# A change to a kernel

A Trainium2 kernel in raw Bass. Each change is traced through the code before it is run; then its result is given, and at the end why.

## The kernel

This version passes the check below. Parts that the changes do not touch are left out, as marked.

~~~python
from contextlib import ExitStack
import numpy as np
import concourse.bass as bass
from concourse import mybir
F32 = mybir.dt.float32
F16 = mybir.dt.float16
BF16 = mybir.dt.bfloat16
I32 = mybir.dt.int32
U32 = mybir.dt.uint32
ALU = mybir.AluOpType
ACT = mybir.ActivationFunctionType
AX = mybir.AxisListType
P = 128
S = 128
D = 256
KB = D // P
HEADS = 16
DK = D // HEADS
PAIR = 2
QB = HEADS // 2
EXP = 8
HID = 1024
HB = HID // P
EPS = 1e-5
LN_X, CTX_X, W_X, QK_X, Y_X, H_X = 10, 6, 8, 6, 6, 6
PARTS = 3
# ... lines 27 to 30 left out
def p2(e):
    return float(2.0 ** e)
class Unit:
    def __init__(self, base, off):
        self.base, self.off = base, off
        self.slot, self.slot4 = off % 2, off % 4
        self.static = isinstance(base, int)
        self.no = base * LOOP + off
        self.turn = base * (LOOP // 2) + off // 2
    def back(self, lag):
        return Unit(self.base, self.off - lag)
    def of(self, buffers):
        return buffers[self.no % len(buffers)]
class Sig:
    def __init__(self, sem, per=1):
        self.sem, self.per = sem, per
    def wait(self, eng, unit, k=None):
        k = self.per if k is None else k
        v = unit.no * self.per + k
        if unit.static and v <= 0:
            return
        eng.wait_ge(self.sem, v)
# ... lines 53 to 55 left out
    def inc(self, dma, unit):
        dma.then_inc(self.sems[unit.slot], 16)
    def wait(self, eng, unit):
        if unit.static and unit.no < 0:
            return
        eng.wait_ge(self.sems[unit.slot], (unit.turn + 1) * (16 * self.n))
def settle(eng, ticks):
    eng.sem_inc(ticks, 1)
def run_steps(eng, tasks, count, depth):
    for s in range(count + depth):
        for lag, task in tasks:
            if 0 <= s - lag < count:
                task(Unit(0, s - lag))
# ... lines 69 to 71 left out
        self.at = {u[0]: i for i, u in enumerate(users)}
    def wait(self, eng, name, unit):
        n = self.at[name]
        step = unit.off + self.users[n][1]
        for m in range(n - 1, n - 1 - 8 * len(self.users), -1):
            _, lag, freed, k = self.users[m % len(self.users)]
            before = Unit(unit.base, step + m // len(self.users) - lag)
            if unit.static and not 0 <= before.off < self.count:
                continue
            freed.wait(eng, before, k)
            return
class Kit:
    def __init__(self, nc, ctx, stage, whole=None):
        self.nc, self.ctx, self.stage, self.whole, self.sems = nc, ctx, stage, whole or self, []
    def sb(self, name, shape, dt):
        return self.ctx.enter_context(self.nc.sbuf_tensor(f"{self.stage}_{name}", shape, dt))
    def ps(self, name, banks=1):
        return self.ctx.enter_context(self.nc.psum_tensor(f"{self.stage}_{name}", [P, 512 * banks], F32))
    def sem(self, name):
        self.whole.sems.append(self.nc.alloc_semaphore(name=f"{self.stage}_{name}"))
        return self.whole.sems[-1]
# ... lines 93 to 95 left out
    def sig(self, name, per=1):
        return Sig(self.sem(name), per)
    def dsig(self, name, n=1):
        return DmaSig([self.sem(f"{name}_a"), self.sem(f"{name}_b")], n)
# ... lines 100 to 103 left out
def together(nc, *programs):
    with nc.Block() as block:
        for name in ("sync", "tensor", "scalar", "vector", "gpsimd"):
            def run(eng, parts=[p[name] for p in programs if name in p]):
                for part in parts:
                    part(eng)
            {"sync": block.sync, "tensor": block.tensor, "scalar": block.scalar, "vector": block.vector,
             "gpsimd": block.gpsimd}[name](run)
# ... lines 112 to 115 left out
    c["ones6"] = k.sb("ones6", [P, D], F16)
# ... lines 117 to 131 left out
def weight_buffers(k, mats, rows):
    out = {}
    for name, w, tr in mats:
        n_out, n_in = w.shape if tr else w.shape[::-1]
        out[name] = tuple(k.sb(f"{name}_{x}", [P, n_in // P, n_out], F16) for x in ("hi", "lo"))
    for name, b in rows:
        out[name] = k.sb(f"{name}_rows", [P, b.shape[0] * b.shape[1]], F16)
    return out
# ... lines 140 to 144 left out
        hi, lo = out[name]
        raw = kk.sb(f"{name}_raw", [P, r // P, n], F32)
# ... lines 147 to 158 left out
        raw, parts = kk.sb(f"{name}_rawrow", [r, n], F32), kk.sb(f"{name}_parts", [r, 2, n], F16)
# ... lines 160 to 162 left out
    s_ld, s_t, s_hi, s_lo, s_row, s_clear = (kk.sem(f"prep_{x}") for x in ("ld", "t", "hi", "lo", "row", "clear"))
    def jobs():
        for n, (blocks, hi, lo) in enumerate(turned):
            yield bank[n % 2][:, 0:len(blocks) * P], hi, lo, n + 1
        for src, hi, lo in plain + biases:
# ... lines 168 to 170 left out
        for to, src in loads:
# ... lines 172 to 189 left out
        for n, (blocks, hi, lo) in enumerate(turned):
# ... lines 191 to 195 left out
    def scalar(act):
        act.wait_ge(s_ld, 16 * len(loads))
        for src, hi, lo, t in jobs():
            if t:
                act.wait_ge(s_t, t)
            act.activation(hi, src, ACT.Copy, scale=p2(W_X)).then_inc(s_hi, 1)
    def vector(v):
        v.wait_ge(s_ld, 16 * len(loads))
        for n, (src, hi, lo, t) in enumerate(jobs()):
# ... lines 205 to 208 left out
def output_bias(kk, w, io, ready):
    column, given = kk.sb("bv_column", [P, KB, 1], F32), kk.sb("bo_rows", [P, D], F32)
    wide = kk.sb("bv_wide", [P, KB, P], F32)
    hi, lo = kk.sb("bv_hi", [P, KB, P], F16), kk.sb("bv_lo", [P, KB, P], F16)
    bank = kk.ps("bv_ps")
    s_ld, s_v, s_pe = (kk.sem(f"bv_{x}") for x in ("ld", "v", "pe"))
# ... lines 215 to 218 left out
    def tensor(pe):
        s_lo, count = ready
# ... lines 221 to 238 left out
class Norm:
# ... lines 240 to 265 left out
    def rstd(self, g, u):
# ... lines 267 to 270 left out
        g.tensor_scalar(self.ve[s][:, :], self.mv[s][:, :, 1], EPS, p2(-2 * LN_X), ALU.add,
                        ALU.mult).then_inc(self.s_ve.sem, 1)
# ... lines 273 to 280 left out
        g.tensor_tensor(self.rs[s][:, :], self.rv[s][:, :], self.valid[:, :], ALU.mult).then_inc(self.s_rs.sem, 1)
    def shift(self, g, u):
        s = u.slot
        g.tensor_scalar(self.nm[s][:, :], self.mv[s][:, :, 0], -1.0, None, ALU.mult).then_inc(self.s_nm.sem, 1)
# ... lines 285 to 287 left out
        g.tensor_tensor(self.nb[s][:, :], self.nm[s][:, :], self.rs[s][:, :], ALU.mult).then_inc(self.s_nb.sem, 1)
    def apply_act(self, act, u, x):
        s = u.slot
        self.s_nb.wait(act, u)
        for a in range(PAIR):
            act.activation(self.xn[s][:, a, :], x[:, a, :], ACT.Identity, bias=self.nb[s][:, a:a + 1],
                           scale=self.rs[s][:, a:a + 1]).then_inc(self.s_xn.sem, 1)
    def split_rows(self, g, u, to, s_high, done):
# ... lines 296 to 298 left out
        g.tensor_copy(to[:, :, 0, :], self.xn[s][:, :, :]).then_inc(s_high.sem, 1)
        s_high.wait(g, u)
        settle(g, self.ticks_g)
        g.tensor_tensor(to[:, :, 1, :], self.xn[s][:, :, :], to[:, :, 0, :], ALU.subtract).then_inc(done.sem, 1)
    def apply(self, g, u, x):
# ... lines 304 to 306 left out
        for a in range(PAIR):
            g.tensor_scalar(self.xn[s][:, a, :], x[:, a, :], self.mv[s][:, a, 0:1],
                            self.rs[s][:, a:a + 1], ALU.subtract, ALU.mult).then_inc(self.s_xn.sem, 1)
# ... lines 310 to 315 left out
def slot_of(buffers, u):
    return buffers[u.slot if len(buffers) == 2 else u.slot4]
def rows_out(sp, dst, rows):
    return sp.dma_start(dst.rearrange("(a s) n -> s a n", a=PAIR), rows.rearrange("p a w d -> p a (w d)"))
def columns_in(sp, to, src):
# ... lines 321 to 327 stand in the diff
    NX = 10
    HB2 = 2 * CH
    exp_scale = p2(-2 * QK_X) * (DK ** -0.5 if first else D ** -0.5)
    x_in, x_out, h_out = (io["x"], io["x1"], io["h"]) if first else (io["x2"], io["x3"], io["h3"])
    with ExitStack() as ctx:
        k = Kit(nc, ctx, f"{k0.stage}_loop", k0.whole)
# ... lines 334 to 352 left out
        x1 = two("x1", [P, PAIR, D], F32)
# ... lines 354 to 358 left out
        qkd = [nc.dram_tensor(f"qk_scratch{int(first)}{i}", (4, D, PAIR * S), F16, kind="Internal").ap() for i in range(2)]
        md = [nc.dram_tensor(f"max_scratch{int(first)}{i}", (PARTS * HEADS, PAIR * S), F16, kind="Internal").ap()
# ... lines 361 to 370 left out
        d_x, d_c, d_xt = k.dsig("d_x"), k.dsig("d_c"), k.dsig("d_xt")
# ... lines 372 to 375 left out
        g = lambda name, per=1: k.sig(name, per)
        s_tx, s_tc, s_xh, s_xl, s_ch, s_cl = g("s_tx"), g("s_tc"), g("s_xh"), g("s_xl"), g("s_ch"), g("s_cl")
        s_q, s_k, s_v, s_qh, s_ql, s_kh, s_kl, s_ve = (g(n) for n in "s_q s_k s_v s_qh s_ql s_kh s_kl s_vev".split())
        s_s, s_mx, s_st, s_e, s_av = (g(n, NP) for n in "s_s s_mx s_st s_e s_av".split())
        s_ye, s_yt, s_rec, s_yn = (g(n, PAIR) for n in "s_ye s_yt s_rec s_yn".split())
        s_m3, s_mt, s_mte = g("s_m3", 6), g("s_mt"), g("s_mte")
# ... lines 382 to 388 stand in the diff
            shared = (("t_1", "t_x", "y0", "t_max"), ("y1", "v", "t_y", "t_c"), ("o", "gate", "q", "k"))
        else:
            plan = [(6, "y1"), (7, "o"), (6, "t_y"), (5, "y0"), (3, "t_max"), (0, "q")]
            shared = ((), ("y1", "o", "y0"), ("t_y", "t_max", "q"))
        read = {"y0": (s_yn, 1), "y1": (s_yn, 2), "t_y": (s_yl, 1), "o": (s_x1, 1), "t_max": (s_mte, 1),
# ... lines 394 to 403 left out
        def half(hh, j):
# ... lines 405 to 408 left out
        with nc.Block() as block:
            @block.sync
            def _(sp):
                def load_x(u):
                    ln0.s_xn.wait(sp, u.back(2))
                    s_x1.wait(sp, u.back(NX))
                    d_x.inc(sp.dma_start(u.of(xin)[:, :, :], xv[u.no]), u)
                def load_xT(u):
                    s_q.wait(sp, u.back(2))
                    d_xt.inc(columns_in(sp, xT[u.slot][:, :, :, :], io["xn"][u.no]), u)
# ... lines 419 to 424 stand in the diff
                def store_x1(u):
                    s_x1.wait(sp, u)
                    d_x1.inc(sp.dma_start(x1v[u.no], x1[u.slot][:, :, :]), u)
                def store_h(u):
                    if not first:
# ... lines 430 to 452 left out
                def stack(u, done, dst, parts):
                    for hh in range(2):
                        for i, part in enumerate(parts):
                            src = part.rearrange("(b h d) n -> h d b n", h=2, d=DK)[hh]
# ... lines 457 to 463 left out
                def stack_k(u):
                    if u.static and u.no < len(kS):
                        sp.wait_ge(s_fill, len(m3) + 2 * (u.no + 1))
# ... lines 467 to 478 left out
                def place_max(u):
                    d_m.wait(sp, u)
                    for hh in range(2):
                        src = md[u.slot].rearrange("(i h b) n -> h i b n", i=PARTS, h=2)[hh]
                        at = 64 * hh + 3 * DK
                        d_mp.inc(sp.dma_start(qS[u.slot4][at:at + PARTS, :, :], src), u)
                if first:
                    tasks = [(0, load_x), (0, load_c), (8, store_x1), (4, store_max), (2, store_k), (2, stack_q),
                             (4, place_max), (2, stack_k), (4, store_ct), (9, store_h), (1, store_q)]
# ... lines 488 to 494 stand in the diff
                    d_h.wait(sp, last)
                    if first:
                        d_ct.wait(sp, last)
                if first:
                    sp.wait_ge(s_idx, 1)
                    sp.dma_start(idx_d, i8[0:n_seq, 0:2]).then_inc(s_idxd, 16)
                    sp.wait_ge(s_idxd, 16)
            @block.gpsimd
            def _(p):
# ... lines 504 to 514 left out
                def maxima(u):
# ... lines 516 to 519 left out
                    part = [m3[s][:, :, 16 * i:16 * i + 16] for i in range(PARTS)]
# ... lines 521 to 546 left out
                def bias_x(u):
# ... lines 548 to 550 left out
                    p.tensor_tensor(x, x, w["bo_b"][:, :].unsqueeze(1).to_broadcast([P, PAIR, D]),
                                    ALU.add).then_inc(s_xb.sem, 1)
# ... lines 553 to 558 left out
                if first:
                    tasks = [(9, rstd1), (2, norm0), (3, bias_x), (4, maxima)]
                else:
                    tasks = [(9, rstd1), (10, rows1), (4, maxima), (4, ctx_as_v)]
                run_steps(p, tasks, units, DEPTH)
            @block.tensor
            def _(pe):
# ... lines 566 to 609 left out
                def kk(u):
# ... lines 611 to 633 left out
                    def go(u):
                        s_mx.wait(pe, u, n)
                        for hh in range(2):
                            pe.matmul(score_bank[:, hh * 512:(hh + 1) * 512], c["identb"][:, :], w["mask"][:, :], start=True,
                                      stop=False, skip_group_check=True)
# ... lines 639 to 661 left out
                    def go(u):
                        s_e.wait(pe, u, n)
                        for hh in range(2):
                            pe.matmul(score_t_bank[:, hh * 512:(hh + 1) * 512], c["identb"][:, :], w["maskT"][:, :],
                                      start=True, stop=False, skip_group_check=True)
# ... lines 667 to 686 left out
                    def go(u):
                        s_ye.wait(pe, u, a + 1)
                        free(f"y{a}", u)
                        for ch in range(CHUNKS):
                            at = slice(ch * P, (ch + 1) * P)
                            m = pe.transpose(ring[f"y{a}"][:, at], yE[u.slot][:, a, at], ident)
                        m.then_inc(s_yt.sem, 1)
# ... lines 694 to 735 left out
            def _(act):
                def hi_part(done, src, dst, after, freed, scale):
                    def go(u):
                        after.wait(act, u)
                        for f, ago in freed:
                            f.wait(act, u.back(ago))
                        act.activation(slot_of(dst, u)[:, 0, :, :], v4(src), ACT.Copy, scale=scale).then_inc(done.sem, 1)
# ... lines 743 to 769 left out
                    def go(u):
                        s_st.wait(act, u, n + 1)
                        s_av.wait(act, u, n - 1)
                        act.activation(pt[n % 2][:, :, :], score_t_bank[:, :].rearrange("p (j n) -> p j n", j=HB2),
                                       ACT.Exp, scale=exp_scale).then_inc(s_e.sem, 1)
                    return go
                def copy_y(a):
                    def go(u):
                        s_av.wait(act, u, 2 * (a + 1))
                        s_yt.wait(act, u.back(2), a + 1)
                        act.activation(yE[u.slot][:, a, :], av_bank[:, :], ACT.Copy).then_inc(s_ye.sem, 1)
# ... lines 781 to 789 left out
                if first:
                    tasks = [(2, hi_k), (4, copy_max), (5, expo(1)), (9, hi_h), (5, copy_y(0)), (5, expo(2)),
                             (2, copy_v), (8, norm1), (1, hi_x), (6, hi_y), (9, copy_gate), (5, expo(3)), (1, hi_q),
                             (5, copy_y(1)), (4, expo(0)), (0, hi_c)]
                else:
                    tasks = [(8, hi_y), (7, expo(3)), (10, norm1), (5, copy_max), (6, expo(0)), (7, copy_y(1)),
# ... lines 796 to 798 left out
            def _(v):
# ... lines 800 to 802 left out
                    def go(u):
                        after.wait(v, u)
                        for f, ago in freed:
                            f.wait(v, u.back(ago))
                        v.scalar_tensor_tensor(out=slot_of(dst, u)[:, w0 + 1, :, :], in0=v4(src), scalar=scale,
                                               in1=slot_of(dst, u)[:, w0, :, :], op0=ALU.mult,
                                               op1=ALU.subtract).then_inc(done.sem, 1)
# ... lines 810 to 819 left out
                def add_x(u):
# ... lines 821 to 827 left out
                    v.scalar_tensor_tensor(out=x1[u.slot][:, :, :],
                                           in0=ring["o"][:, :].rearrange("p (a n) -> p a n", a=PAIR),
                                           scalar=p2(-Y_X - W_X), in1=u.of(xin)[:, :, :], op0=ALU.mult,
                                           op1=ALU.add).then_inc(s_x1.sem, 1)
# ... lines 832 to 834 left out
                def row_max(n):
                    a, g4 = n // 2, n % 2
                    def go(u):
                        s_s.wait(v, u, n + 1)
                        if n == 0:
                            s_m3.wait(v, u.back(2))
                        to = mx[u.slot][:, a, :].rearrange("p (h g j) -> p h g j", h=2, g=2)[:, :, g4, :]
                        v.tensor_reduce(to, score_bank[:, :].rearrange("p (h j n) -> p h j n", h=2, j=CH), AX.X,
                                        ALU.max).then_inc(s_mx.sem, 1)
                    return go
                def norm_y(a):
                    def go(u):
                        s_yt.wait(v, u, a + 1)
                        s_y2.wait(v, u.back(2))
                        y = ring[f"y{a}"][:, :].rearrange("p (h n) -> p h n", n=2 * DK)
                        v.reciprocal(rec[u.slot][:, a, :], y[:, :, DK]).then_inc(s_rec.sem, 1)
                        s_rec.wait(v, u, a + 1)
                        r = rec[u.slot][:, a, :].rearrange("p (hh b) -> p hh b", hh=2).unsqueeze(3)
                        v.tensor_tensor(yn[u.slot][:, a, :].rearrange("p (b hh d) -> p hh b d", hh=2, d=DK),
                                        y[:, :, 0:DK].rearrange("p (hh b) d -> p hh b d", hh=2),
                                        r.to_broadcast([P, 2, QB, DK]), ALU.mult).then_inc(s_yn.sem, 1)
                    return go
                def top(u):
# ... lines 858 to 863 left out
                    if u.static and u.no == 0:
                        v.max_index(i8[:, :], g8[0][:, 0, :], gl[0][:, 0, :]).then_inc(s_idx, 1)
                    v.tensor_copy(glog_top[:, bass.ts(u.no, PAIR), :], g8[u.slot][:, :, 0:2]).then_inc(s_gt.sem, 1)
                if first:
                    tasks = [(4, row_max(2)), (8, add_x), (2, lo_x), (7, lo_y), (4, row_max(3)), (1, norm0_stats),
                             (2, lo_q), (6, norm_y(0)), (8, norm1_stats), (10, top), (1, lo_c), (2, lo_k),
                             (3, row_max(0)), (6, norm_y(1)), (3, row_max(1)), (9, lo_h)]
                else:
                    tasks = [(6, norm_y(0)), (3, row_max(1)), (8, norm1_stats), (6, norm_y(1)), (3, row_max(2)),
                             (1, lo_q), (7, add_x), (3, row_max(3)), (6, lo_y), (2, row_max(0))]
                run_steps(v, tasks, units, DEPTH)
def gates(kk, top, gate, n_seq):
    e, d = kk.sb("gate_e", [P, n_seq], F32), kk.sb("gate_d", [P, n_seq], F32)
    s = kk.sem("s_gate")
    def vector(v):
        v.tensor_tensor(d[:, :], top[:, :, 1], top[:, :, 0], ALU.subtract).then_inc(s, 1)
        v.wait_ge(s, 2)
        v.tensor_scalar(d[:, :], e[:, :], 1.0, None, ALU.add).then_inc(s, 1)
        v.wait_ge(s, 3)
        v.reciprocal(d[:, :], d[:, :]).then_inc(s, 1)
        v.wait_ge(s, 4)
        v.tensor_scalar(gate[:, :, 0], d[:, :], p2(-H_X - W_X), None, ALU.mult).then_inc(s, 1)
        v.wait_ge(s, 5)
        v.tensor_tensor(gate[:, :, 1], gate[:, :, 0], e[:, :], ALU.mult)
    def scalar(act):
# ... lines 889 to 933 stand in the diff
        idx, units = w["idx"], listed.shape[1]
# ... lines 935 to 945 stand in the diff
                                                         skip_runtime_bounds_check_because="VectorE has clamped them")
    return values
def experts(nc, k0, c, w, late, io, n_seq, gate):
    units = n_seq // PAIR
    NC = PAIR * 2 * 2
    with ExitStack() as ctx:
        k = Kit(nc, ctx, f"{k0.stage}_loop", k0.whole)
        two = lambda name, shape, dt: [k.sb(f"{name}{i}", shape, dt) for i in range(2)]
# ... lines 954 to 960 stand in the diff
        hh = [k.sb(f"hh{i}", [P, 4, S], F16) for i in range(NH)]
        hl = [k.sb(f"hl{i}", [P, 4, S], F16) for i in range(NH)]
        hid_bank = [k.ps(f"hid{i}") for i in range(4)]
        y_bank = [[k.ps(f"moe_y{a}{ex}") for ex in range(2)] for a in range(PAIR)]
        d_h, d_x, d_o, d_xr = k.dsig("m_h"), k.dsig("m_x"), k.dsig("m_o"), k.dsig("m_xr")
# ... lines 966 to 972 stand in the diff
            @block.sync
            def _(sp):
# ... lines 975 to 992 stand in the diff
                    ln.rstd(g, u)
                    ln.shift(g, u)
                def rows(u):
                    d_xr.wait(g, u.back(2))
                    ln.split_rows(g, u, xr[u.slot], s_xrh, s_xr)
                def bias(u):
# ... lines 999 to 1005 stand in the diff
                def read(u):
                    values = read_experts(nc, pe, w["idx"], u.no, slice(0, 6))
                    e_before.update({2: values[0], 3: values[1]})
                    e_now.update(enumerate(values[2:]))
                def read_last(u):
                    if u.static and u.no == units - 1:
                        values = read_experts(nc, pe, w["idx"], units, slice(0, 2))
                        e_before.update({2: values[0], 3: values[1]})
                def up(n):
                    a, ex, half = n // 4, n // 2 % 2, n % 2
                    def go(u):
# ... lines 1017 to 1020 left out
                        for j in range(4):
                            cols = slice((4 * half + j) * P, (4 * half + j + 1) * P)
# ... lines 1023 to 1030 left out
                def down(n, table):
                    a, ex, half = n // 4, n // 2 % 2, n % 2
                    def go(u):
                        s_lo.wait(pe, u, n + 1)
                        if n % 4 == 0:
                            s_x2.wait(pe, u.back(1), a + 1)
                        e = table[2 * a + ex]
                        o = y_bank[a][ex]
                        for j in range(4):
# ... lines 1040 to 1050 stand in the diff
                for n in range(NC):
                    tasks.append((1, up(n)))
                    tasks.append((1, down(n - 3, e_now)) if n >= 3 else (2, down(n + NC - 3, e_before)))
                run_steps(pe, tasks, units, 3)
            @block.scalar
            def _(act):
                e_now = {}
                def read(u):
                    e_now.update(enumerate(read_experts(nc, act, w["idx"], u.no, slice(2, 6))))
                def gelu(n):
                    a, ex, half = n // 4, n // 2 % 2, n % 2
                    def go(u):
                        s_m1.wait(act, u, n + 1)
                        s_lo.wait(act, u, n + 1 - NF)
                        e = e_now[2 * a + ex]
                        for j in range(4):
                            i = act.activation(hf[n % NF][:, j, :], hid_bank[n % 4][:, j * S:(j + 1) * S], ACT.Gelu,
                                               bias=w["b1"][:, bass.ds(e * HB + (4 * half + j), 1)],
                                               scale=p2(-LN_X - W_X))
                        i.then_inc(s_ge.sem, 1)
# ... lines 1071 to 1077 left out
            def _(v):
                def split(n):
                    def go(u):
                        s_ge.wait(v, u, n + 1)
                        s_m2.wait(v, u, n + 1 - NH)
                        v.tensor_scalar(hh[n % NH][:, :, :], hf[n % NF][:, :, :], p2(H_X), None, ALU.mult)\
                         .then_inc(s_hi.sem, 1)
                        s_hi.wait(v, u, n + 1)
                        v.scalar_tensor_tensor(out=hl[n % NH][:, :, :], in0=hf[n % NF][:, :, :], scalar=p2(H_X),
# ... lines 1087 to 1121 stand in the diff
            "wo": (k.sb("wo2_hi", [P, KB, D], F16), k.sb("wo2_lo", [P, KB, D], F16)),
            "mask": k.sb("mask4", [P, CH * S], BF16), "maskT": k.sb("maskT4", [P, CH * S], BF16),
            "valid": k.sb("valid", [P, PAIR], F32), "bo_b": k.sb("bo_b", [P, D], F32)}
def prepare_shared_heads(kk, c, w, io):
    masked = -1e20 * p2(2 * QK_X)
    bd = [kk.sb(f"bd{i}", [P, P], F32) for i in range(3)]
# ... lines 1128 to 1131 left out
    b1, b2, b3, b4 = (kk.ps(f"sh_ps{i}") for i in range(4))
    s_z, s_ld, s_mk, s_pe, s_v, s_a, s_row = (kk.sem(f"sh_{x}") for x in ("z", "ld", "mk", "pe", "v", "a", "row"))
    def gpsimd(g):
# ... lines 1135 to 1137 left out
        g.dma_start(w["bo_b"][:, :], io["L1_xattn_bo"].to_broadcast([P, D])).then_inc(s_ld, 16)
        g.dma_start(wo[:, :, :], io["L1_xattn_Wo"].rearrange("(b p) n -> p b n", p=P)).then_inc(s_ld, 16)
        g.wait_ge(s_z, 3)
        for t, name in zip(bd, ("Wq", "Wk", "Wv")):
            for h in range(P // DK):
                at = slice(h * DK, (h + 1) * DK)
                g.dma_start(t[at, at], io[f"L1_xattn_{name}"]).then_inc(s_ld, 16)
    def tensor(pe):
        pe.wait_ge(s_ld, 16 * (3 * (P // DK) + 2))
# ... lines 1147 to 1158 left out
    def scalar(act):
        act.wait_ge(s_pe, 1)
        act.activation(w["wa"][0][:, 0, :], b1[:, 0:P], ACT.Copy, scale=p2(W_X)).then_inc(s_a, 1)
        act.wait_ge(s_pe, 3)
        act.activation(w["wo"][0][:, :, :], v4(b3[:, :]), ACT.Copy, scale=p2(W_X)).then_inc(s_a, 1)
    def vector(v):
        v.wait_ge(s_pe, 2)
        v.tensor_copy(woT[:, :, :], v4(b2[:, :])).then_inc(s_v, 1)
# ... lines 1167 to 1172 left out
        v.tensor_scalar(away[:, :], w["valid"][:, :], masked, None, ALU.mult).then_inc(s_row, 1)
        v.wait_ge(s_row, 2 + PAIR)
        for j in range(CH):
            v.tensor_scalar(w["mask"][:, j * S:(j + 1) * S], mi[:, :], 0.0, away[:, 0:1], ALU.is_equal,
                            ALU.mult).then_inc(s_v, 1)
# ... lines 1178 to 1187 left out
F_X = 4
# ... lines 1189 to 1192 left out
    for _ in range(STEPS):
# ... lines 1194 to 1200 left out
        lo, hi = 0, int(np.array(4.0 * FIRE, np.float32).view(np.uint32))
# ... lines 1202 to 1209 left out
def spiking(nc, k0, c, w, io, n_seq):
    units = n_seq // PAIR
    NC = HB // 2
    at_least = spike_steps()
    with ExitStack() as ctx:
# ... lines 1215 to 1227 left out
        d_h, d_x, d_o = k.dsig("p_h"), k.dsig("p_x"), k.dsig("p_o")
        s_m1, s_r, s_q, s_hi, s_m2 = (k.sig(f"p_{n}", NC) for n in "m1 r q hi m2".split())
        V_LOW = NC // 2
# ... lines 1231 to 1245 left out
        with nc.Block() as block:
            @block.sync
            def _(sp):
# ... lines 1249 to 1254 left out
                def store(u):
# ... lines 1256 to 1261 left out
            def _(pe):
                def up(n):
                    def go(u):
# ... lines 1265 to 1268 left out
                        for j in range(2):
                            cols = slice((2 * n + j) * P, (2 * n + j + 1) * P)
# ... lines 1271 to 1292 left out
                tasks = []
# ... lines 1294 to 1298 left out
            def _(act):
                def relu(n):
                    def go(u):
                        s_m1.wait(act, u, n + 1)
                        s_q.wait(act, u.back(1), n + 1)
                        act.activation(r[n][:, :, :], v4(hid_bank[n][:, :]), ACT.Relu,
                                       scale=p2(F_X // 2 - LN_X - W_X)).then_inc(s_r.sem, 1)
                    return go
                def square(n):
                    def go(u):
                        s_r.wait(act, u, n + 1)
                        s_m2.wait(act, u.back(1), n + 1)
                        act.activation(fh[n][:, :, :], r[n][:, :, :], ACT.Square).then_inc(s_hi.sem, 1)
                    return go
                def copy_y(u):
                    s_m2.wait(act, u)
                    s_out.wait(act, u.back(2))
                    act.activation(y[u.slot][:, :, :], y_bank[u.slot][:, :].rearrange("p (a n) -> p a n", a=PAIR), ACT.Copy,
                                   scale=p2(-F_X - W_X)).then_inc(s_y.sem, 1)
                tasks = []
# ... lines 1319 to 1324 left out
            def _(g):
                def sq(n):
                    def go(u):
                        s_r.wait(g, u, n + 1)
                        wait_low(g, u.back(1), n)
                        g.tensor_tensor(q[n][:, :, :], r[n][:, :, :], r[n][:, :, :], ALU.mult).then_inc(s_q.sem, 1)
                    return go
                def low(n):
                    return lambda u: low_part(g, u, n)
                tasks = []
# ... lines 1335 to 1338 left out
            def _(v):
                def count(n):
                    def go(u):
# ... lines 1342 to 1348 left out
                        v.scalar_tensor_tensor(out=cnt[n % 2][:, :, :], in0=yy, scalar=at_least[n],
                                               in1=cnt[(n - 1) % 2][:, :, :], op0=ALU.is_ge,
                                               op1=ALU.add).then_inc(s_sp.sem, 1)
                    return go
                def add_spikes(u):
                    d_x.wait(v, u)
                    d_o.wait(v, u.back(2))
                    s_sp.wait(v, u)
                    v.scalar_tensor_tensor(out=out[u.slot][:, :, :], in0=cnt[(STEPS - 1) % 2][:, :, :], scalar=1.0 / STEPS,
                                           in1=x3[u.slot][:, :, :], op0=ALU.mult, op1=ALU.add).then_inc(s_out.sem, 1)
                def low(n):
                    return lambda u: low_part(v, u, n)
                run_steps(v, [(1, low(0)), (1, low(1))] + [(2, count(n)) for n in range(STEPS)] + [(2, add_spikes)], units, 3)
def build(nc, io, n_seq=128):
    with ExitStack() as ctx:
        k = Kit(nc, ctx, "all")
        for name in ("x1", "x2", "x3"):
            io[name] = nc.dram_tensor(f"{name}_scratch", (n_seq, S, D), F32, kind="Internal").ap()
# ... lines 1367 to 1380 stand in the diff
            mats = [("wq", io["L0_xattn_w_q"], True), ("wk", io["L0_xattn_w_k"], True), ("wv", io["L0_xattn_w_v"], True),
                    ("wo", io["L0_xattn_w_o"], True), ("wg", io["L0_ffn_Wg"], False)]
            biases = [("bq", io["L0_xattn_b_q"]), ("bk", io["L0_xattn_b_k"]), ("bg", io["L0_ffn_bg"])]
            w = weight_buffers(k1, mats, biases)
            w["bo_b"] = k1.sb("bo_b", [P, D], F32)
            with ExitStack() as tmp:
                kk = Kit(nc, tmp, "prep1", k1)
# ... lines 1388 to 1404 stand in the diff
            k3 = Kit(nc, c3, "phase3")
            attention(nc, k3, c, w_late, io, n_seq, False)
            k3.end_phase()
        with ExitStack() as c4:
            k4 = Kit(nc, c4, "phase4")
            spiking(nc, k4, c, w_late, io, n_seq)
_ROWS = ("L0_xattn_b_q", "L0_xattn_b_k", "L0_xattn_b_v", "L0_xattn_b_o", "L0_ffn_bg", "L1_xattn_bo")
def kernel(**inputs):
# ... lines 1413 to 1416 left out
    arrays, io = {}, {}
    short = {"ctx_1024": "ctx", "mask_1x1xSxS2_ik1": "mask"}
    for name, value in inputs.items():
# ... lines 1420 to 1424 left out
        io[key] = nc.dram_tensor(f"in_{key}", a.shape, mybir.dt.from_np(a.dtype), kind="ExternalInput").ap()
    n_seq = io["x"].shape[0]
    io["out"] = nc.dram_tensor("out_x", tuple(io["x"].shape), F32, kind="ExternalOutput").ap()
# ... lines 1428 to 1430 left out
~~~

## The check

Each version is built for the chip and then run in the instruction-level simulator with its race detector on. The run must end, and the outputs must be finite and agree with the reference within bounds. A version can fail by a data race, a semaphore race, a deadlock, NaN or inf, wrong values, a read of memory that it has not written, or a refusal by the build. The simulator fills memory that was never written with NaN and refuses most reads of bytes that still belong to an earlier tile.

## Change 1, to the kernel above

~~~diff
--- before.py
+++ after.py
@@ -321,7 +321,7 @@
     return sp.dma_start(to.rearrange("p w b n -> p (w b) n"), src, transpose=True)
 def v4(t):
     return t.rearrange("p (b n) -> p b n", b=KB)
-def attention(nc, k0, c, w, io, n_seq, first, glog_top=None, idx_d=None):
+def attention(nc, k0, c, w, io, n_seq, first, glog_top=None, idx_d=None, raw_ahead=()):
     units = n_seq // PAIR
     NP = 4
     DEPTH = 10
@@ -382,7 +382,7 @@
         s_y2, s_yh, s_yl, s_o, s_x1, s_t1, s_hh, s_hl = (g(n) for n in "s_y2 s_yh s_yl s_o s_x1 s_t1 s_hh s_hl".split())
         s_g, s_gl, s_g8, s_gt = g("s_g"), g("s_gl"), g("s_g8", PAIR), g("s_gt")
         s_xb, s_hrh, s_hr = g("s_xb"), g("s_hrh"), g("s_hr")
-        s_idx, s_idxd = k.sem("s_idx"), k.sem("s_idxd")
+        s_idx, s_idxd, s_late = k.sem("s_idx"), k.sem("s_idxd"), k.sem("s_late")
         if first:
             plan = [(10, "t_1"), (7, "y1"), (3, "v"), (8, "o"), (2, "t_x"), (7, "t_y"), (10, "gate"), (2, "q"),
                     (1, "t_c"), (6, "y0"), (2, "k"), (4, "t_max")]
@@ -419,6 +419,17 @@
                 def load_r(u):
                     s_x1.wait(sp, u.back(2))
                     d_x.inc(sp.dma_start(u.of(xin)[:, :, :], xv[u.no]), u)
+                def ahead(u):
+                    n, at = divmod(u.no - units // 2, 4)
+                    if n not in range(4) or at:
+                        return
+                    if first:
+                        raw, sem = raw_ahead[n]
+                        src = expert_sources(io)[n]
+                        sp.dma_start(raw_view(raw, src), src).then_inc(sem, 16)
+                    else:
+                        to, src = (w["wf"], io["wfr"]) if n < 2 else (w["wp"], io["wpr"])
+                        sp.dma_start(to[n % 2], src[n % 2], transpose=True).then_inc(s_late, 16)
                 def load_c(u):
                     (s_tc if first else s_ve).wait(sp, u.back(2))
                     d_c.inc(sp.dma_start(cin[u.slot][:, :, :], cv[u.no]), u)
@@ -488,7 +499,9 @@
                 else:
                     tasks = [(3, store_q), (3, stack_k), (5, store_max), (7, load_r), (3, stack_q), (4, load_c),
                              (5, place_max), (0, load_xT), (8, store_x1), (10, store_h)]
-                run_steps(sp, tasks, units, DEPTH)
+                run_steps(sp, tasks + [(0, ahead)], units, DEPTH)
+                if not first:
+                    sp.wait_ge(s_late, 64)
                 for s in range(2):
                     last = Unit(0, units - 2 + s)
                     d_x1.wait(sp, last)
@@ -889,45 +902,79 @@
         act.wait_ge(s, 1)
         act.activation(e[:, :], d[:, :], ACT.Exp).then_inc(s, 1)
     return {"vector": vector, "scalar": scalar}
+def late_views(region):
+    part = [region[:, i * HID:(i + 1) * HID].bitcast(F16) for i in range(4)]
+    wf = tuple(t.rearrange("p (b n) -> p b n", b=KB) for t in part[0:2])
+    wp = tuple(t.rearrange("p (b n) -> p b n", b=HB) for t in part[2:4])
+    return {"wf": wf, "wp": wp}
+def late_pieces(io):
+    pieces = []
+    for name, to in (("L1_ffn_W_fc", "wfr"), ("L1_ffn_W_proj", "wpr")):
+        rows, cols = io[name].shape
+        for i in range(rows // P):
+            for j in range(cols // D):
+                at = (slice(i * P, (i + 1) * P), slice(j * D, (j + 1) * D))
+                pieces.append((io[name][at], io[to][0][at], io[to][1][at]))
+    return pieces
+def expert_sources(io):
+    out = []
+    for e in range(EXP):
+        for i in range(2):
+            at = slice(i * KB // 2, (i + 1) * KB // 2)
+            out.append(io["L0_ffn_W1"][e].rearrange("(b p) n -> p b n", p=P)[:, at, :])
+            at = slice(i * HB // 2, (i + 1) * HB // 2)
+            out.append(io["L0_ffn_W2"][e].rearrange("(b p) n -> p b n", p=P)[:, at, :])
+    return out
+def raw_view(raw, src):
+    return raw.rearrange("p (b n) -> p b n", b=src.shape[1])
 def expert_buffers(k, n_seq):
     return {"w1_hi": k.sb("w1_hi", [P, EXP, KB, HID], F16), "w1_lo": k.sb("w1_lo", [P, EXP, KB, HID], F16),
             "w2": k.sb("w2", [P, EXP, HB, 2, D], F16),
             "b1": k.sb("b1T", [P, EXP * HB], F32),
             "idx": k.sb("idx", [1, n_seq // PAIR + 1, 8], U32)}
-def prepare_experts(kk, c, w, io, idx_d):
-    SLOTS, HALVES = 4, 2
+def prepare_experts(kk, c, w, io, idx_d, first_raw, s_first):
+    LAST = 6
+    sources = expert_sources(io)
     jobs = []
     for e in range(EXP):
-        for i in range(HALVES):
-            at = slice(i * KB // HALVES, (i + 1) * KB // HALVES)
-            jobs.append((io["L0_ffn_W1"][e].rearrange("(b p) n -> p b n", p=P)[:, at, :],
-                         w["w1_hi"][:, e, at, :], w["w1_lo"][:, e, at, :]))
-            at = slice(i * HB // HALVES, (i + 1) * HB // HALVES)
-            jobs.append((io["L0_ffn_W2"][e].rearrange("(b p) n -> p b n", p=P)[:, at, :],
-                         w["w2"][:, e, at, 0, :], w["w2"][:, e, at, 1, :]))
-    raw = [kk.sb(f"expert_raw{i}", [P, KB * HID // HALVES], F32) for i in range(SLOTS)]
+        for i in range(2):
+            at = slice(i * KB // 2, (i + 1) * KB // 2)
+            jobs.append((w["w1_hi"][:, e, at, :], w["w1_lo"][:, e, at, :]))
+            at = slice(i * HB // 2, (i + 1) * HB // 2)
+            jobs.append((w["w2"][:, e, at, 0, :], w["w2"][:, e, at, 1, :]))
+    more = [kk.sb(f"expert_raw{i}", [P, HID], F32) for i in range(4)]
+    raw = first_raw + [t[:, :] for t in more]
+    slots = len(raw)
     b1r = kk.sb("b1_raw", [EXP * HB, P], F32)
     listed = kk.sb("experts_listed", [1, idx_d.shape[0] // PAIR, 2 * PAIR], U32)
     bank = kk.ps("b1_ps")
-    s_ld = [kk.sem(f"expert_ld{i}") for i in range(SLOTS)]
+    s_ld = s_first + [kk.sem(f"expert_ld{i}") for i in range(len(more))]
     s_hi, s_lo, s_b, s_t, s_i = (kk.sem(f"expert_{x}") for x in ("hi", "lo", "b", "t", "i"))
     def view(i):
-        return raw[i % SLOTS][:, :].rearrange("p (b n) -> p b n", b=jobs[i][1].shape[1])
+        return raw_view(raw[i % slots], sources[i])
     def sync(sp):
+        for i in range(len(first_raw), slots):
+            sp.dma_start(view(i), sources[i]).then_inc(s_ld[i], 16)
         sp.dma_start(b1r[:, :], io["L0_ffn_b1"].rearrange("e (b p) -> (e b) p", p=P)).then_inc(s_b, 16)
         sp.dma_start(listed[:, :, :], idx_d.rearrange("(o u a) n -> o u (a n)", o=1, a=PAIR)).then_inc(s_i, 16)
-        for i, (src, hi, lo) in enumerate(jobs):
-            if i >= SLOTS:
-                sp.wait_ge(s_lo, i - SLOTS + 1)
-            sp.dma_start(view(i), src).then_inc(s_ld[i % SLOTS], 16)
+        for i in range(slots, len(jobs)):
+            sp.wait_ge(s_lo, i - slots + 1)
+            sp.dma_start(view(i), sources[i]).then_inc(s_ld[i % slots], 16)
     def tensor(pe):
         pe.wait_ge(s_b, 16)
         pe.transpose(bank[:, 0:EXP * HB], b1r[:, :], c["ident"][0:EXP * HB, 0:EXP * HB]).then_inc(s_t, 1)
-    def scalar(act):
-        for i, (src, hi, lo) in enumerate(jobs):
-            act.wait_ge(s_ld[i % SLOTS], 16 * (i // SLOTS + 1))
-            act.activation(hi, view(i), ACT.Copy, scale=p2(W_X)).then_inc(s_hi, 1)
+    def high(act, some):
+        for i in some:
+            act.wait_ge(s_ld[i % slots], 16 * (i // slots + 1))
+            act.activation(jobs[i][0], view(i), ACT.Copy, scale=p2(W_X)).then_inc(s_hi, 1)
+    def low(v, some):
+        for i in some:
+            hi, lo = jobs[i]
+            v.wait_ge(s_hi, i + 1)
+            v.scalar_tensor_tensor(out=lo, in0=view(i), scalar=p2(W_X), in1=hi, op0=ALU.mult,
+                                   op1=ALU.subtract).then_inc(s_lo, 1)
     def vector(v):
+        low(v, range(len(jobs) - LAST))
         v.wait_ge(s_t, 1)
         v.tensor_copy(w["b1"][:, :], bank[:, 0:EXP * HB])
         v.wait_ge(s_i, 16)
@@ -935,11 +982,9 @@
         v.memset(idx[:, 0:1, 0:2], 0)
         v.tensor_scalar(idx[:, 0:units, 2:6], listed[:, :, :], EXP - 1, None, ALU.min)
         v.tensor_scalar(idx[:, 1:units + 1, 0:2], listed[:, :, 2:4], EXP - 1, None, ALU.min)
-        for i, (src, hi, lo) in enumerate(jobs):
-            v.wait_ge(s_hi, i + 1)
-            v.scalar_tensor_tensor(out=lo, in0=view(i), scalar=p2(W_X), in1=hi, op0=ALU.mult,
-                                   op1=ALU.subtract).then_inc(s_lo, 1)
-    return {"sync": sync, "tensor": tensor, "scalar": scalar, "vector": vector}
+    rest = range(len(jobs) - LAST, len(jobs))
+    return ({"sync": sync, "tensor": tensor, "scalar": lambda act: high(act, range(len(jobs) - LAST)), "vector": vector},
+            {"scalar": lambda act: high(act, rest), "vector": lambda v: low(v, rest)})
 def read_experts(nc, eng, idx, row, cols):
     at = idx[0:1, bass.ds(row, 1), cols].rearrange("p o n -> p (o n)")
     _, values = nc.values_load_multi_w_load_instructions(at, engines=[eng.engine], min_val=0, max_val=EXP - 1,
@@ -954,7 +999,6 @@
         hT = two("moe_h", [P, 2, KB, PAIR * S], F16)
         x1 = two("moe_x1", [P, PAIR, D], F32)
         x2 = two("moe_x2", [P, PAIR, D], F32)
-        sums = [k.sb(f"moe_t{i}", [P, PAIR, D], F32) for i in range(2)]
         xr = two("moe_xr", [P, PAIR, 2, D], F16)
         NH, NF = 4, 2
         hf = [k.sb(f"hf{i}", [P, 4, S], F32) for i in range(NF)]
@@ -966,7 +1010,13 @@
         ln = Norm(k, "ln0b", c, k.sem("ticks_v"), k.sem("ticks_g"), late["valid"], products=1)
         s_xrh, s_xr, s_xb = k.sig("m_xrh"), k.sig("m_xr"), k.sig("m_xb")
         s_m1, s_ge, s_hi, s_lo, s_m2 = (k.sig(f"m_{n}", NC) for n in "m1 ge hi lo m2".split())
-        s_t, s_x2 = k.sig("m_t", 3 * PAIR), k.sig("m_x2", PAIR)
+        s_t, s_x2 = k.sig("m_t", 5 * PAIR), k.sig("m_x2", PAIR)
+        s_b2, s_b2x = k.sem("m_b2"), k.sem("m_b2x")
+        pieces = late_pieces(io)
+        lw = k.sb("late_raw", [P, D], F32)
+        lh, ll = k.sb("late_hi", [P, D], F16), k.sb("late_lo", [P, D], F16)
+        d_lw, d_ls = k.dsig("m_lw"), k.dsig("m_ls", 2)
+        s_lx, s_lh, s_ll = k.sig("m_lx"), k.sig("m_lh"), k.sig("m_ll")
         x1v = io["x1"].rearrange("(u a) s d -> u s a d", a=PAIR)
         x2v = io["x2"].rearrange("(u a) s d -> u s a d", a=PAIR)
         with nc.Block() as block:
@@ -975,18 +1025,32 @@
                 def load(u):
                     s_m1.wait(sp, u.back(2))
                     d_h.inc(sp.dma_start(hT[u.slot][:, :, :, :], io["h"][u.no]), u)
-                    s_t.wait(sp, u.back(2))
+                    if u.no == 0:
+                        sp.dma_start(w["b2"], io["L0_ffn_b2"].rearrange("(o e) d -> o (e d)", o=1).to_broadcast([P, EXP * D])
+                                     ).then_inc(s_b2, 16)
+                    s_x2.wait(sp, u.back(2))
                     d_x.inc(sp.dma_start(x1[u.slot][:, :, :], x1v[u.no]), u)
+                def load_late(u):
+                    if u.no < len(pieces):
+                        s_ll.wait(sp, u.back(1))
+                        d_lw.inc(sp.dma_start(lw[:, :], pieces[u.no][0]), u)
+                def store_late(u):
+                    if u.no < len(pieces):
+                        s_lh.wait(sp, u)
+                        s_ll.wait(sp, u)
+                        d_ls.inc(sp.dma_start(pieces[u.no][1], lh[:, :]), u)
+                        d_ls.inc(sp.dma_start(pieces[u.no][2], ll[:, :]), u)
                 def store_rows(u):
                     s_xr.wait(sp, u)
                     d_xr.inc(rows_out(sp, io["xn"][u.no], xr[u.slot][:, :, :, :]), u)
                 def store(u):
                     s_xb.wait(sp, u)
                     d_o.inc(sp.dma_start(x2v[u.no], x2[u.slot][:, :, :]), u)
-                run_steps(sp, [(0, load), (3, store_rows), (3, store)], units, 3)
+                run_steps(sp, [(3, store_late), (2, load_late), (0, load), (3, store_rows), (3, store)], units, 3)
                 for s in range(2):
                     d_o.wait(sp, Unit(0, units - 2 + s))
                     d_xr.wait(sp, Unit(0, units - 2 + s))
+                    d_ls.wait(sp, Unit(0, len(pieces) - 2 + s))
             @block.gpsimd
             def _(g):
                 def factors(u):
@@ -999,7 +1063,17 @@
                     x = x2[u.slot][:, :, :]
                     g.tensor_tensor(x, x, late["bo_b"][:, :].unsqueeze(1).to_broadcast([P, PAIR, D]),
                                     ALU.add).then_inc(s_xb.sem, 1)
-                run_steps(g, [(2, factors), (2, rows), (2, bias)], units, 3)
+                def halves(u):
+                    if u.no >= len(pieces):
+                        return
+                    d_lw.wait(g, u)
+                    d_ls.wait(g, u.back(1))
+                    g.tensor_scalar(lw[:, :], lw[:, :], p2(W_X), None, ALU.mult).then_inc(s_lx.sem, 1)
+                    s_lx.wait(g, u)
+                    g.tensor_copy(lh[:, :], lw[:, :]).then_inc(s_lh.sem, 1)
+                    s_lh.wait(g, u)
+                    g.tensor_tensor(ll[:, :], lw[:, :], lh[:, :], ALU.subtract).then_inc(s_ll.sem, 1)
+                run_steps(g, [(2, factors), (2, rows), (2, bias), (2, halves)], units, 3)
             @block.tensor
             def _(pe):
                 e_now, e_before = {}, {}
@@ -1040,11 +1114,8 @@
                             row = w["w2"][:, bass.ds(e, 1), 4 * half + j, :, :].rearrange("p o t n -> p (o t n)")
                             pe.matmul(o[:, :], hh[n % NH][:, j, :], row, start=half == 0 and j == 0, stop=False,
                                       skip_group_check=True)
-                            m = pe.matmul(o[:, 0:D], hl[n % NH][:, j, :], row[:, 0:D], start=False, stop=False,
-                                          skip_group_check=True)
-                        if half == 1:
-                            m = pe.matmul(o[:, 0:D], c["ones6"][:, 0:S], w["b2"][:, bass.ds(e * D, D)], start=False,
-                                          stop=True, skip_group_check=True)
+                            m = pe.matmul(o[:, 0:D], hl[n % NH][:, j, :], row[:, 0:D], start=False,
+                                          stop=half == 1 and j == 3, skip_group_check=True)
                         m.then_inc(s_m2.sem, 1)
                     return go
                 tasks = [(1, read), (2, read_last)]
@@ -1087,35 +1158,55 @@
                                                in1=hh[n % NH][:, :, :], op0=ALU.mult, op1=ALU.subtract)\
                          .then_inc(s_lo.sem, 1)
                     return go
+                e_now = {}
+                def read(u):
+                    if u.no == 0:
+                        v.wait_ge(s_b2, 16)
+                        v.tensor_scalar(w["b2"], w["b2"], p2(H_X + W_X), None, ALU.mult).then_inc(s_b2x, 1)
+                        v.wait_ge(s_b2x, 1)
+                    e_now.update(enumerate(read_experts(nc, v, w["idx"], u.no, slice(2, 6))))
+                def weight(u, a, ex):
+                    return gate[:, bass.ds(u.no * PAIR + a, 1), ex]
+                def add_bias(a):
+                    def go(u):
+                        if a == 0:
+                            d_x.wait(v, u)
+                        at = x1[u.slot][:, a, :]
+                        for ex in range(2):
+                            if ex:
+                                s_t.wait(v, u, 5 * a + ex)
+                            v.scalar_tensor_tensor(out=at, in0=w["b2"][:, bass.ds(e_now[2 * a + ex] * D, D)],
+                                                   scalar=weight(u, a, ex), in1=at, op0=ALU.mult,
+                                                   op1=ALU.add).then_inc(s_t.sem, 1)
+                    return go
                 def add(a):
                     def go(u):
                         s_m2.wait(v, u, 4 * (a + 1))
                         if a == 0:
-                            d_x.wait(v, u)
                             d_o.wait(v, u.back(2))
                         at = x1[u.slot][:, a, :]
                         for i in range(4):
                             ex, part = i // 2, i % 2
-                            to, done = (sums[i % 2][:, a, :], s_t) if i < 3 else (x2[u.slot][:, a, :], s_x2)
+                            to, done = (at, s_t) if i < 3 else (x2[u.slot][:, a, :], s_x2)
+                            s_t.wait(v, u, 5 * a + i + 2)
                             v.scalar_tensor_tensor(out=to, in0=y_bank[a][ex][:, part * D:(part + 1) * D],
-                                                   scalar=gate[:, bass.ds(u.no * PAIR + a, 1), ex], in1=at,
+                                                   scalar=weight(u, a, ex), in1=at,
                                                    op0=ALU.mult, op1=ALU.add).then_inc(done.sem, 1)
-                            if i < 3:
-                                s_t.wait(v, u, 3 * a + i + 1)
-                            at = to
                     return go
                 def norm_stats(u):
                     s_x2.wait(v, u)
                     ln.stats(v, u, x2[u.slot])
-                tasks = []
+                tasks = [(1, read)]
                 for n in range(NC):
                     tasks.append((1, split(n)))
+                    if n == 5:
+                        tasks.append((1, add_bias(0)))
                     if n == 3:
                         tasks.append((2, norm_stats))
                     if n == 2:
                         tasks.append((2, add(1)))
                     if n == NC - 1:
-                        tasks.append((1, add(0)))
+                        tasks += [(1, add(0)), (1, add_bias(1))]
                 run_steps(v, tasks, units, 3)
 def shared_head_buffers(k):
     return {"wa": (k.sb("wa_hi", [P, 1, P], F16), k.sb("wa_lo", [P, 1, P], F16)),
@@ -1367,14 +1458,17 @@
         io["h"] = nc.dram_tensor("h_scratch", (n_seq // PAIR, P, 2, KB, PAIR * S), F16, kind="Internal").ap()
         for name in ("xn", "h3"):
             io[name] = nc.dram_tensor(f"{name}_scratch", (n_seq // PAIR, PAIR * S, 2 * D), F16, kind="Internal").ap()
+        io["wfr"] = nc.dram_tensor("wfr_scratch", (2, HID, D), F16, kind="Internal").ap()
+        io["wpr"] = nc.dram_tensor("wpr_scratch", (2, D, HID), F16, kind="Internal").ap()
         io["ct"] = nc.dram_tensor("ct_scratch", (n_seq // PAIR, 2, D, PAIR * S), F16, kind="Internal").ap()
         idx_d = nc.dram_tensor("idx_scratch", (n_seq, 2), U32, kind="Internal").ap()
         top = k.sb("top", [P, n_seq, 2], F32)
         gate = k.sb("gate", [P, n_seq, 2], F32)
         c, make_constants = constants(k)
-        late_mats = [("wf", io["L1_ffn_W_fc"], True), ("wp", io["L1_ffn_W_proj"], True)]
-        late_rows = [("b2", io["L0_ffn_b2"])]
-        w_late = weight_buffers(k, late_mats, late_rows)
+        region = k.sb("region", [P, 4 * HID], F32)
+        first_raw = [region[:, i * HID:(i + 1) * HID] for i in range(4)]
+        s_first = [k.sem(f"first_raw{i}") for i in range(4)]
+        w_late = late_views(region)
         w_late.update(shared_head_buffers(k))
         with ExitStack() as c1:
             k1 = Kit(nc, c1, "phase1")
@@ -1388,17 +1482,16 @@
                 split, clear_rows, place_rows, ready = prepare_weights(kk, c, w, mats, biases)
                 load_bias, fold_bias = output_bias(kk, w, io, ready)
                 together(nc, {"gpsimd": clear_rows}, make_constants, load_bias, split, fold_bias, {"sync": place_rows})
-            attention(nc, k1, c, w, io, n_seq, True, top, idx_d)
+            attention(nc, k1, c, w, io, n_seq, True, top, idx_d, list(zip(first_raw, s_first)))
             k1.end_phase()
         with ExitStack() as c2:
             k2 = Kit(nc, c2, "phase2")
             w = expert_buffers(k2, n_seq)
-            w["b2"] = w_late["b2"]
+            w["b2"] = region[:, 0:EXP * D]
             with ExitStack() as tmp:
                 kk = Kit(nc, tmp, "prep2", k2)
-                split, clear_rows, place_rows, _ = prepare_weights(kk, c, w_late, late_mats, late_rows)
-                together(nc, {"gpsimd": clear_rows}, gates(kk, top, gate, n_seq), split, prepare_shared_heads(kk, c, w_late, io),
-                         prepare_experts(kk, c, w, io, idx_d), {"gpsimd": place_rows})
+                most, rest = prepare_experts(kk, c, w, io, idx_d, first_raw, s_first)
+                together(nc, gates(kk, top, gate, n_seq), most, prepare_shared_heads(kk, c, w_late, io), rest)
             experts(nc, k2, c, w, w_late, io, n_seq, gate)
             k2.end_phase()
         with ExitStack() as c3:
~~~

### Trace

1. The hunks in order.
   - `attention` gains `raw_ahead` and the semaphore `s_late`.
   - On sync, `ahead` issues four prefetches (first layer: region slices) or four transposing loads (second layer: `wf`, `wp`). A `wait_ge(s_late, 64)` follows in the second layer.
   - New helpers: `late_views`, `late_pieces`, `expert_sources`, `raw_view`.
   - `prepare_experts` goes from 4 to 8 raw slots, with semaphores `s_first + expert_ld`. Its 32 jobs are split 26 + 6.
   - `experts` drops `sums`. It adds `lw`, `lh`, `ll`, the signals `m_lw`, `m_ls`, `m_lx`, `m_lh`, `m_ll`, the `b2` load, gpsimd `halves`, and vector `read` and `add_bias`. `s_t` becomes 10 per unit, and the PE bias matmul goes.
   - `build` adds the DRAM scratches `wfr` and `wpr` and the tensor `region`. It removes the late `prepare_weights`.

2. Trips of `ahead`. With `n_seq=128`, `units` is 64, so `divmod(u.no - 32, 4)` gives n=0..3 with `at`=0 at units 32, 36, 40, 44. Unit 28 gives n=-1, outside `range(4)`; unit 48 gives n=4, also outside. All four jobs are issued and `s_late` reaches 4*16=64, matching the wait. The actual `x.shape[0]` is not printed, and the default 128 is used here. No partial value of `s_late` is waited on.

3. Do the four prefetches match the jobs? Sources 0..3 are W1 half 0 [128,1,1024], W2 half 0 [128,4,256], W1 half 1 and W2 half 1. Each fills 1024 fp32, one region slice. `i*KB//2` is i and `i*HB//2` is 4i. Jobs are appended in the same order, so `view(i)` and `jobs[i]` agree in shape.

4. Slot reuse in the preparation. Slots 4..7 are loaded at once by sync, and jobs 8..31 wait `s_lo >= i-7`. Job 8 goes to slot 0 after job 0's low part. Its act wait is 16*(8//8+1)=32 on `s_first[0]`: 16 from phase 1 plus 16. Job 31 waits `s_lo >= 24` and act waits 64 on slot 7, the fourth load. `low(i)` waits `s_hi >= i+1`, so act's read of the slot is over too. `s_first` is allocated on `k` and not on `k1`, so it is not in the list of phase 1 semaphores. The body of `end_phase` is left out.

5. Can the split deadlock? Act runs gates, jobs 0..25, shared heads, jobs 26..31; vector runs the same order. Sync's largest need is `s_lo` 24, reached within the first 26. PE's `s_b` and vector's `s_t` depend on early DMAs only. The shared heads' tensor program waits on gpsimd DMAs and on its own engines, none of which waits for the rest jobs in the printed lines. Jobs 26..31 come after it on both engines, so no ring forms.

6. Space. The old late weights took 8192+8192+4096=20480 bytes per partition against 16384 for `region`. The four extra raws take 16384, as the old four did. In the loop, `sums` gave 4096 and the late buffers take 1024+512+512=2048. Nothing grows.

7. Region lifetime. `w["b2"]` covers 2048 fp32, slices 0 and 1, last read as raw by jobs 24..29. The b2 DMA is in the `nc.Block` of `experts`, after the preparation block has closed. It adds 16 to `s_b2`; vector waits 16, scales in place, and waits `s_b2x >= 1` before any `add_bias`. Phase 3 overwrites the region from unit 32 on, when phase 2 has ended, and b2 has no reader there.

8. Bias scale. The gate holds `p2(-H_X - W_X)` and b2 is multiplied by 2^14, so the product is the gate times b2. The removed PE matmul leaves `stop` on half 1, j=3, while `start` stays on the first matmul of the bank. The Trainium skill's PSUM page says `last_mm` has no effect on accumulation and the first matmul clears the bank's bits, so the sums remain right.

9. `s_t` counts. Vector order for unit u is `add_bias(0)` (1,2), `add(0)` (3,4,5), `add_bias(1)` (6,7), then in the next step at n=2 `add(1)` (8,9,10). `add_bias(0)` of u+1 comes at n=5, after it. The waits are 5a+1 for ex=1 and 5a+2, 5a+3, 5a+4, 5a+5 for i=0..3. For a=1, i=0 this asks 7, already issued. Each in-place read of x1 therefore follows its writer's completion. Final i=3 writes `x2` and adds to `s_x2`.

10. x1 reload. `load(u)` now waits `s_x2(u-2)`, full at 2 per unit. That instruction is the last reader of x1, so the move from `s_t` covers the new last read. Does it stall? `add(1)` of u-2 runs in vector step u at n=2, behind splits of u-1, which need only `load(u-1)`. PE `down(7)` of u-2 is in its step u. `add_bias(0)` of u-1 needs `d_x` from sync step u-1. No ring.

11. `d_x` is waited in `add_bias(0)`, before `add_bias(1)` on the same queue. `d_o(u-2)` remains before the first x2 write. `e_now` is refreshed at lag 1, and both biases of that unit are in the same vector step.

12. Late pieces. The old `True` flag gives `W_fc` as [1024,256], 8 pieces, and `W_proj` as [256,1024], 2*4=8 pieces; 16 in all. Gpsimd `halves(u)` waits `d_lw(u)` and `d_ls(u-1)`, then scales, waits `s_lx`, copies, waits `s_lh`, subtracts. Every gpsimd dependence has a wait. `load_late(u)` waits `s_ll(u-1)`, which follows all reads of `lw`.

13. Is there a ring in those? At sync step s, `store_late(s-3)` precedes `load_late(s-2)`. Store u-1 is issued in step u+2, before load u, and both precede `halves(u)`'s needs. `halves(u-1)` needs `store_late(u-2)`, from step u+1. Unit 0 waits on unit -1 and both `wait` methods return. `rows` and `bias` ahead of `halves` on gpsimd need stats of the same unit, done at vector step u+2, which needs no later sync step. Last: `d_ls` per slot is 8 units*2*16=256, and the final waits for units 14 and 15 ask 8*32=256. Each parity's next increment comes only after its earlier wait was met.

14. Transposed layout. `wf` is [128,2,1024] from [1024,256], giving wf[p,b,n]=W[n,128b+p]; `wp` is [128,8,256] from [256,1024]. This is the same form as `columns_in`. Elements are fp16, rows are multiples of 16, offsets of 4096 bytes are 32-byte aligned, and the issuer is sync. The skill's DMA page names two transposing streams as the hazard; the printed transposes are all on sync. A builder limit on 1024 source rows is not something the skill states.

15. Weighing. No failure was found in the printed lines. The riskiest new access is the in-place x1 accumulation against reload, closed by `s_x2.wait(sp, u.back(2))` and the `5 * a + i + 2` waits. Next come the prefetch across phases, closed by `act.wait_ge(s_ld[i % slots], ...)`, and the large transposes, closed by `sp.wait_ge(s_late, 64)`. The forecast is a pass, with residual doubt over the hidden `end_phase` and builder limits.

Verdict before the run: it passes the check (chance of passing: 82 in 100).

### Result

The version passed the check. It also gave the right result on a Trainium2 chip.

## Why change 1 passed

A near version deadlocked:

~~~text
DeadlockException: Deadlock detected!
simulate(): machine quiescent with 8 timeline(s) still parked — deadlock:
  Core 0: SP waits for PL, PL waits for SP.
  Core 0: SP is stuck at I-28648 (DMACopy, kernel.py:1036): phase2_loop_m_ll (Sem157) is 1 and must be >= 2. PL I-29293 (TensorTensor, kernel.py:1075) would add 1, but comes 2 instructions after I-29289, where PL is stuck; 14 more instructions would add to it.
  Core 0: PL is stuck at I-29289 (TensorScalarPtr, kernel.py:1071): phase2_loop_m_ls_a (Sem153) is 0 and must be >= 32. SP I-28655 (DMACopy, kernel.py:1041) would add 16, but comes 4 instructions after I-28648, where SP is stuck; 15 more instructions would add to it.
[cut]
~~~

From that version to this one:

~~~diff
--- before.py
+++ after.py
@@ -1047,5 +1047,5 @@
                     s_xb.wait(sp, u)
                     d_o.inc(sp.dma_start(x2v[u.no], x2[u.slot][:, :, :]), u)
-                run_steps(sp, [(0, load), (1, load_late), (3, store_rows), (3, store), (3, store_late)], units, 3)
+                run_steps(sp, [(3, store_late), (2, load_late), (0, load), (3, store_rows), (3, store)], units, 3)
                 for s in range(2):
                     d_o.wait(sp, Unit(0, units - 2 + s))
~~~

The easiest place to break was the ring between sync and Pool over the late weight pieces. `halves(u)` waits `d_ls.wait(g, u.back(1))`, so the stores of unit u-1 must be issued first. `load_late(u)` waits `s_ll.wait(sp, u.back(1))`, so it sits behind `halves(u-1)`.

In the passing task list, sync step s issues `store_late(s-3)` and then `load_late(s-2)`. That load needs `halves(s-3)`, which needs `store_late(s-4)`, issued one step earlier.

The near version had `(1, load_late)` before `(3, store_late)`. In step 3, `load_late(2)` waits for `halves(1)`, which waits for `store_late(0)`. That store stands later in the same sync step.

The message shows this state. SP is stuck with `m_ll` at 1, needing 2. PL is stuck with `m_ls_a` at 0, needing 32. The two stores that would raise it come behind SP's stuck load.

The deciding rule comes from the code and the message: each engine meets its waits in program order, so an engine must not wait for work that depends on its own later instruction. The result on the chip agrees with the pass.

The trace in hindsight. The forecast was right. Step 13 decided it: "Store u-1 is issued in step u+2, before load u" and "`halves(u-1)` needs `store_late(u-2)`, from step u+1". In the passing version load u stands in step u+2, behind both stores. In the near version `store_late(u-2)` was also in step u+1, but load u stood ahead of it in that same step.

Step 7 is false in "last read as raw by jobs 24..29". With 8 slots, slices 0 and 1 last hold jobs 24 and 25; 26 to 29 use slots 2 to 5. The closure stands, since the preparation block ends first.

Step 15 ranked the x1 accumulation as riskiest and did not name this ring.

Step 2 rested on the default `n_seq`, step 4 on the left-out `end_phase` and step 14 on an unknown builder limit. The pass and the chip run settle the last two for this kernel.

To carry over. When software-pipelined load, compute and store stages with single buffers are added to one sync queue, write out the steps with their lags and check that each load's wait depends only on stores issued earlier in that queue, including the order within one step.
